# A change to a kernel

A Trainium2 kernel in raw Bass. Each change is traced through the code before it is run; then its result is given, and at the end why.

## The inputs

The reference program's inputs, by name, type and shape:

~~~text
L0_attn_a_x: float32 [8, 512, 256]
L0_attn_a_Wq: float32 [512, 256]
L0_attn_a_Wkv_down: float32 [64, 256]
L0_attn_a_Wk_up: float32 [512, 64]
L0_attn_a_Wv_up: float32 [512, 64]
L0_attn_a_Wo: float32 [256, 512]
L0_attn_b_w_qkv: float32 [256, 768]
L0_attn_b_b_qkv: float32 [768]
L0_attn_b_w_out: float32 [256, 256]
L0_attn_b_b_out: float32 [256]
L0_ffn_wqkv: float32 [2, 256, 1536]
L0_ffn_q_scale: float32 [2, 64]
L0_ffn_k_scale: float32 [2, 64]
L0_ffn_wo: float32 [2, 512, 256]
L0_ffn_ln_g: float32 [2, 256]
L0_ffn_ln_b: float32 [2, 256]
L0_ffn_w1: float32 [2, 256, 1364]
L0_ffn_b1: float32 [2, 1364]
L0_ffn_w2: float32 [2, 682, 256]
L0_ffn_b2: float32 [2, 256]
~~~

## The kernel

This version passes the check below. Parts that the changes do not touch are left out, as marked.

~~~python
from contextlib import ExitStack
import numpy as np
import concourse.bass as bass
from concourse import mybir
F32 = mybir.dt.float32
ALU = mybir.AluOpType
ACT = mybir.ActivationFunctionType
AX = mybir.AxisListType.X
P = 128
SEQS, TOKENS, DIM = 8, 512, 256
TILES = TOKENS // P
FC = DIM // P
HEADS, HD = 8, 64
INNER = HEADS * HD
PAIRS = HEADS // 2
RANK = 64
BHEADS, BHD, BROW = 16, 16, 32
GROUPS = BHEADS * BROW // P
HID = int(DIM * 4 * 2 / 3)
HC = -(-HID // P)
HLAST = HID - (HC - 1) * P
DEPTH = 2
WINDOW = 128
EPS_LN, EPS_B = 1e-5, 1e-6
DEN_MIN, DEN_MAX = 1e-12, 2.0 ** 62
MASKED = -1e30
LOW = 3e38
EXP_TABLES = "natural_log_exp_and_others"
PLAN = [("a", 0), ("f", 0), ("f", 1), ("b", 0), ("f", 0), ("f", 1)]
UNITS = len(PLAN) * SEQS
BSTEPS = GROUPS * 4 * 2
def stage_of(u):
    return PLAN[u // SEQS][0]
def depth_of(u):
    return PLAN[u // SEQS][1]
STEPS = {"a": 2 * HEADS, "f": HEADS, "b": BSTEPS}
PER_OUT = {"a": 4, "f": 2, "b": 8}
ATT = [(u, k) for u in range(UNITS) for k in range(STEPS[stage_of(u)])]
def ring_slots():
    slots, before, last = {}, {}, {}
    n_prob = 0
    for n, (u, k) in enumerate(ATT):
        ring = 4 if stage_of(u) == "b" else 3
        names = {"prob": f"prob{n_prob % ring}", "st": f"st{n % 4}", "pt": f"pt{n % 2}"}
        n_prob += 1
        slots[u, k] = names
        before[u, k] = {kind: last.get(name) for kind, name in names.items()}
        for name in names.values():
            last[name] = (u, k)
    return slots, before
SLOTS, BEFORE = ring_slots()
ENGINE = {}
for _e, _kinds in {
        "PE": "xt qk vv spread aq lat ak av bqkv bk bq score bden bdot turn_a turn_b mix sel proj xt2 up_g up_h down",
        "ACT": "xt_c raw v_c q_c aq_c lat_c av_c bsq bk_c bq_c bnum bguess exp pt_a out olog gelu",
        "DVE": "bn_h nrm_h cos ss join k_c ak_c row bss bclip bmul low inv pt_b out_b res bn_f bn_f2 nrm_f xt2_c gate hid res2",
        "POOL": "rstd_h sin rn brow bias_b bclose mask wt rstd_f bias back rot pad_out pad_down pad_v",
        "SP": "load_in load_out load_rot load_up kept moved back_in store"}.items():
    for _k in _kinds.split():
        ENGINE[_k] = _e
B_COST = {"bclip": (0.15, 0.27), "bnum": (0.1, 0.27), "bguess": (0.25, 0.54), "bclose": (0.2, 0.6), "bmul": (0.4, 0.55),
          "exp": (0.45, 0.26), "turn_a": (0.05, 0.14), "turn_b": (0.05, 0.14), "pt_a": (0.12, 0.135),
          "pt_b": (0.12, 0.135), "mix": (0.1, 0.25), "mask": (0.8, 0.0)}
def cost(kind, u, i):
    st = stage_of(u)
    if kind in ("score", "mix") and st != "b":
        return 2.8 if i % 2 else 0.0
    if kind in B_COST and st == "b":
        return B_COST[kind][0] + B_COST[kind][1] * (i % 4 + 1)
    if kind in ("bden", "bdot"):
        return 0.25 + 0.23 * (i % 4 + 1)
    by_stage = {
        "low": {"a": 1.3, "f": 2.2}, "exp": {"a": 1.6, "f": 2.9}, "inv": {"a": 0.9, "f": 0.15}, "wt": {"a": 1.2, "f": 2.2},
        "turn_a": {"a": 0.6, "f": 0.6}, "turn_b": {"a": 0.6, "f": 0.45}, "pt_a": {"a": 0.65, "f": 0.65},
        "pt_b": {"a": 0.65, "f": 0.6}}
    if kind in by_stage:
        return by_stage[kind][st]
    flat = {"xt": 1.2, "qk": 3.6, "vv": 3.6, "spread": 1.2, "aq": 3.6, "lat": 1.8, "ak": 1.8, "av": 1.8, "bqkv": 2.7,
            "bk": 0.6, "bq": 0.6, "proj": 1.9, "xt2": 1.2, "up_g": 3.6, "up_h": 3.6, "down": 2.8,
            "xt_c": 1.3, "raw": 2.2, "v_c": 1.1, "q_c": 0.7, "aq_c": 1.1, "lat_c": 0.6, "av_c": 1.1, "bsq": 1.3,
            "bk_c": 0.65, "bq_c": 0.65, "out": 0.7, "olog": 1.4, "sel": 0.9, "out_b": 2.1,
            "gelu": 5.6, "bn_h": 2.4, "nrm_h": 1.3, "cos": 1.4, "ss": 1.5, "join": 2.7, "k_c": 0.65, "ak_c": 1.25,
            "row": 1.1, "bss": 0.9, "res": 1.3,
            "bn_f": 1.0, "bn_f2": 1.8, "nrm_f": 1.9, "xt2_c": 1.4, "gate": 1.5, "hid": 1.6, "res2": 1.3,
            "rstd_h": 1.2, "sin": 3.4, "rn": 3.4, "brow": 3.0, "bias_b": 2.5,
            "rstd_f": 1.2, "bias": 2.5, "back": 2.5, "rot": 4.0, "pad_out": 1.0, "pad_down": 0.3, "pad_v": 4.0}
    return flat.get(kind, 0.2)
LANDING = {"load_in": 9.0, "load_out": 6.0, "load_rot": 6.0, "load_up": 12.0, "kept": 5.0, "moved": 3.2, "back_in": 4.0}
def paired(u, k):
    return (u, k if stage_of(u) == "b" else k | 1)
def normed_before(u):
    return max([v for v in range(u) if stage_of(v) != "f" or depth_of(v) == 0], default=-1)
def parts_of(u):
    st, n, b = stage_of(u), u // SEQS, u % SEQS
    steps, out = STEPS[st], []
    final = (lambda k, i=0: (k, u, i))
    def put(kind, i, due, *follows):
        out.append((kind, i, due, [f for f in follows if f is not None]))
    def made():
        if n == 0:
            return None
        if PLAN[n - 1][0] != "f":
            return ("res", u - SEQS, 0)
        return ("back" if PLAN[n - 1][1] == DEPTH - 1 else "res2", u - SEQS, 0)
    def used(v):
        return ("mix", v, STEPS[stage_of(v)] - 1) if v >= 0 else None
# ... lines 107 to 160 left out
            put("spread", i, at + .05, final("join", i))
            put("q_c", i, at + .05, final("spread", i), used(u - 2))
            put("k_c", i, at + .05, final("spread", i), used(u - 2))
        for i in range(2):
            put("vv", i, h + .2 + .4 * i, final("xt_c"), ("load_in", n * SEQS, 0))
            put("v_c", i, h + .2 + .4 * i, final("vv", i), used(u - 2))
    else:
        for i in range(4):
            at = h + .08 + .22 * i
            put("bqkv", i, at, final("xt_c"), ("load_in", n * SEQS, 0))
            back2 = (u, i - 2) if i >= 2 else (u - 1, i + 2)
            back1 = (u, i - 1) if i >= 1 else (u - 1, 3)
            put("row", i, at, final("bqkv", i), ("brow", *back2), ("bsq", *back2), ("sin", u - 1, 3), ("cos", u - 1, 3))
            put("bsq", i, at, final("row", i), ("bss", *back1), ("ss", u - 1, 3), ("pad_v", 3 * SEQS + min(b, 1), 0),
                used(u - 2))
            put("bss", i, at, final("bsq", i), ("rn", u - 1, 3), ("brow", *back2))
            put("brow", i, at, final("row", i), final("bss", i), used(u - 2), ("pad_v", 3 * SEQS + min(b, 1), 0))
    for k in range(steps):
        old = BEFORE[u, k]
        at = u + k / steps
        turned = [("turn_a", *old["prob"]), ("turn_b", *old["prob"])] if old["prob"] else []
        scaled = [("wt", *old["st"]), ("inv", *old["st"]), ("exp", *old["st"])] if old["st"] else []
        mixed = [("mix", *paired(*old["pt"]))] if old["pt"] else []
        if st == "b":
            g = k // 8
            if k % 8 == 0:
                for kind in ("bk", "bq"):
                    put(kind, g, at - 4 / steps, final("brow", 3))
                    free = (u, 8 * (g - 1) - 1) if g >= 2 else (u - 1, 8 * (g + 3) - 1)
                    put(kind + "_c", g, at - 4 / steps, final(kind, g), ("bden", *free), ("bdot", *free),
                        ("down", u - 1, 3))
            put("bden", k, at, final("bk_c", g), final("bq_c", g))
            put("bdot", k, at, final("bk_c", g), final("bq_c", g))
            three = (u, k - 3) if k >= 3 else (u - 1, k + steps - 3)
            put("bclip", k, at, final("bden", k), ("bmul", *three), ("up_h", u - 1, 2))
            put("bnum", k, at, final("bdot", k), *turned, ("down", u - 1, 3))
            put("bguess", k, at + .5 / steps, final("bclip", k), ("bmul", *three), ("down", u - 1, 3),
                ("back", u - 1, 0))
            put("bclose", k, at + 1 / steps, final("bguess", k))
            put("bmul", k, at + 1.5 / steps, final("bclose", k), final("bnum", k), *scaled)
            late = 1.5 / steps
        else:
            if st == "f":
                put("score", k, at, final("q_c", 3), final("k_c", 3))
            else:
                put("score", k, at, final("aq_c", 1), final("ak_c", 1))
            put("low", k, at, final("score", k | 1), *scaled, *(turned if st == "f" else []))
            late = 0.0
        at += late
        put("exp", k, at + 1 / steps, final("bmul" if st == "b" else "low", k), *turned)
        if st == "b":
            put("mask", k, at + 1 / steps, final("exp", k))
            for side in "ab":
                put("turn_" + side, k, at + 2 / steps, final("mask", k))
                put("pt_" + side, k, at + 2 / steps, final("turn_" + side, k), *mixed)
            o_free = ("out", u, k // 8 - 1) if k >= 8 else ("out", u - 1, PAIRS - 1)
            put("mix", k, at + 3 / steps, final("pt_a", k), final("pt_b", k), final("bsq", 3), o_free)
            if k % 8 == 7:
                g = k // 8
                room = ("out_b", u, g - 1) if g else ("out_b", u - 1, PAIRS - 1)
                put("out", g, at + 3 / steps, final("mix", k), room, ("down", u - 1, 3))
                put("sel", g, at + 3 / steps, final("out", g))
                put("olog", g, at + 3 / steps, final("sel", g), room, ("down", u - 1, 3), ("nrm_f", u - 1, 0))
                put("out_b", g, at + 3 / steps, final("olog", g), ("proj", u - 1, 3))
            continue
        put("inv", k, at + 1 / steps, final("exp", k))
        put("wt", k, at + 1 / steps, final("inv", k))
        put("turn_a", k, at + 2 / steps, final("wt", k), final("inv", k))
        put("pt_a", k, at + 2 / steps, final("turn_a", k), *mixed)
        put("turn_b", k, at + 2 / steps, final("wt", k), final("inv", k))
# ... lines 231 to 270 left out
READERS = {"xt": ["xt_c"], "qk": ["raw"], "vv": ["v_c"], "spread": ["q_c", "k_c"], "aq": ["aq_c"], "lat": ["lat_c"],
           "ak": ["ak_c"], "av": ["av_c"], "bqkv": ["row"], "bk": ["bk_c"], "bq": ["bq_c"], "bden": ["bclip"],
           "bdot": ["bnum"], "score": ["low", "exp"], "turn_a": ["pt_a"], "turn_b": ["pt_b"], "sel": ["olog", "out_b"], "xt2": ["xt2_c"],
           "up_g": ["gate"], "up_h": ["hid"], "proj": ["res"], "down": ["res2"]}
def holder_of(part):
    kind, u, i = part
    if kind == "turn_b" and stage_of(u) == "b":
        return ("turn_a", u, i)
    return (kind, u, 0) if kind in ("proj", "down") else part
NARROW = ("bk", "bq", "turn_a", "turn_b", "sel")
HOP = 0.2
def ordered():
    parts, queues = {}, {}
    for u in range(UNITS):
        for kind, i, due, follows in parts_of(u):
            parts[kind, u, i] = (due, follows)
            queues.setdefault(kind, []).append((kind, u, i))
    heads = {kind: 0 for kind in queues}
    free_at = {e: 0.0 for e in ("PE", "ACT", "DVE", "POOL", "SP")}
    order = {e: [] for e in free_at}
    end, place, before = {}, {}, {}
    rings = {"wide": [None] * 3, "narrow": [None]}
    ready = {}
    def ready_at(part):
        if part not in ready:
            at = 0.0
            for f in parts[part][1]:
                if f in parts:
                    if f not in end:
                        return None
                    same = ENGINE[f[0]] == ENGINE[part[0]]
                    at = max(at, end[f] + (0.06 if same else HOP))
            kind, u, i = part
            for r in READERS.get(kind, ()):
                for f in parts.get((r, u, i), (0, ()))[1]:
                    if f in parts and f[0] != kind and f[0] not in READERS[kind]:
                        if f not in end:
                            return None
                        at = max(at, end[f] - cost(kind, u, i))
            ready[part] = at
        return ready[part]
    def buffer_at(part):
        kind, u, i = part
        if holder_of(part) != part:
            return (0.0, place[holder_of(part)]) if holder_of(part) in place else None
        ring = "narrow" if kind in NARROW and not (kind == "turn_a" and stage_of(u) == "b") else "wide"
        best = None
        for k, holder in enumerate(rings[ring]):
            at = 0.0
            if holder is not None:
                hk, hu, hi = holder
                last = [(r, hu, 0 if hk in ("proj", "down") else hi) for r in READERS[hk]]
                if hk == "turn_a" and stage_of(hu) == "b":
                    last.append(("pt_b", hu, hi))
                last = [r for r in last if r in parts]
                if any(r not in end for r in last):
                    continue
                at = max(end[r] for r in last) + HOP
            if best is None or at < best[0]:
                best = (at, f"{ring}{k}")
        return best
    left = len(parts)
    while left:
        pick = None
# ... lines 335 to 356 left out
        kind, u, i = part
# ... lines 358 to 371 left out
ORDER, PLACE, HELD, QUEUES = ordered()
NTH = {part: k + 1 for kind in QUEUES for k, part in enumerate(QUEUES[kind])}
def nth(kind, u, i=0):
    return NTH.get((kind, u, i), 0)
def local_span(t):
    return slice(256 * t + (P if t == 0 else 0), 256 * (t + 1))
class Gate:
    def __init__(self, eng):
        self.eng, self.seen = eng, {}
    def wait_ge(self, sem, value):
        if value > self.seen.get(id(sem), 0):
            self.seen[id(sem)] = value
            self.eng.wait_ge(sem, value)
class Signals:
    pass
SEMS = ("const zero bn_h var_h rstd_h nrm_h xt xt_c qk raw sq sin cos ss clip rn add join spread q_c k_c vv v_c "
# ... lines 388 to 391 left out
def build(nc, d):
    stack = ExitStack()
    with stack:
        def sb(name, *shape):
            return stack.enter_context(nc.sbuf_tensor(name, [P, *shape], F32))
        S = {name: stack.enter_context(nc.semaphore("s_" + name)) for name in SEMS}
        S_X = [stack.enter_context(nc.semaphore(f"s_x{b}")) for b in range(SEQS)]
        S_SAVED = [stack.enter_context(nc.semaphore(f"s_saved{b}")) for b in range(SEQS)]
# ... lines 400 to 410 left out
        ident = sb("ident", P)
# ... lines 412 to 427 left out
        turned = [sb(f"turned{s}", 2 * INNER) for s in range(2)]
# ... lines 429 to 435 left out
        prob = {f"prob{i}": sb(f"prob{i}", 2 * TOKENS) for i in range(3)}
# ... lines 437 to 443 left out
        q_rows = [b_hid[:, 512 * i:512 * i + 512] for i in range(2)]
        k_rows = [b_hid[:, 1024 + 512 * i:1536 + 512 * i] for i in range(2)]
# ... lines 446 to 448 left out
        wide = {f"wide{i}": stack.enter_context(nc.psum_tensor(f"wide{i}", [P, 1024], F32)) for i in range(3)}
        o_ps = stack.enter_context(nc.psum_tensor("o_ps", [P, 512], F32))
        turn_ps = stack.enter_context(nc.psum_tensor("turn_ps", [P, 512], F32))
        def rows4(a, t, lo, n):
            return a[:, :, t * P:(t + 1) * P].rearrange("p g (h e) -> p g h e", e=BROW)[:, :, :, lo:lo + n]
        def load_count(n, of):
            per = {"load_in": {"a": 4, "f": 1, "b": 2}, "load_out": {"a": 1, "f": 1, "b": 5}}[of]
            return 16 * sum(per[PLAN[k][0]] for k in range(n + 1))
        def f_count(n):
            return sum(PLAN[k][0] == "f" for k in range(n + 1))
        def resid_ready(gate, u):
            n, b = u // SEQS, u % SEQS
            if n == 0:
                gate.wait_ge(S_X[b], 16)
            elif PLAN[n - 1][0] != "f":
                gate.wait_ge(S["res"], nth("res", u - SEQS))
            elif PLAN[n - 1][1] == DEPTH - 1:
                gate.wait_ge(S["back"], nth("back", u - SEQS))
            else:
                gate.wait_ge(S["res2"], nth("res2", u - SEQS))
# ... lines 469 to 472 left out
        def low_count(u, i):
            return low_after[u, i]
        def psum_read(pe, part):
# ... lines 476 to 495 left out
            elif kind == "bk":
                pe.wait_ge(S["bk_c"], nth("bk_c", u, i))
            elif kind == "bq":
                pe.wait_ge(S["bq_c"], nth("bq_c", u, i))
            elif kind == "xt2":
                pe.wait_ge(S["xt2_c"], nth("xt2_c", u))
# ... lines 502 to 522 left out
            elif kind == "bden":
                pe.wait_ge(S["bclip"], nth("bclip", u, i))
            elif kind == "bdot":
                pe.wait_ge(S["bnum"], nth("bnum", u, i))
        def prob_free(gate, u, i):
            if BEFORE[u, i]["prob"]:
                gate.wait_ge(S["turn_a"], nth("turn_a", *BEFORE[u, i]["prob"]))
                gate.wait_ge(S["turn_b"], nth("turn_b", *BEFORE[u, i]["prob"]))
        def st_free(gate, u, i):
            if BEFORE[u, i]["st"]:
                v, j = BEFORE[u, i]["st"]
                if stage_of(v) == "b":
                    gate.wait_ge(S["exp"], nth("exp", v, j))
                else:
                    gate.wait_ge(S["wt"], nth("wt", v, j))
                if stage_of(v) == "a":
                    gate.wait_ge(S["wt_b"], nth("inv", v, j))
        def pt_free(gate, u, i):
            if BEFORE[u, i]["pt"]:
                gate.wait_ge(S["mix"], nth("mix", *paired(*BEFORE[u, i]["pt"])))
        def att_done(gate, u):
            if u >= 0:
                gate.wait_ge(S["mix"], nth("mix", u, STEPS[stage_of(u)] - 1))
        def x_t_read(gate, u):
            if u < 0:
                return
            if stage_of(u) == "a":
                gate.wait_ge(S["aq"], nth("aq", u, 1))
                gate.wait_ge(S["lat"], nth("lat", u))
            elif stage_of(u) == "b":
                gate.wait_ge(S["bqkv"], nth("bqkv", u, TILES - 1))
            else:
                gate.wait_ge(S["qk"], nth("qk", u, TILES - 1))
                gate.wait_ge(S["vv"], nth("vv", u, 1))
        def rows_free(gate, u, g):
            if g >= 2:
                gate.wait_ge(S["bden"], nth("bden", u, 8 * (g - 1) - 1))
                gate.wait_ge(S["bdot"], nth("bdot", u, 8 * (g - 1) - 1))
            elif u > 3 * SEQS:
                gate.wait_ge(S["bden"], nth("bden", u - 1, 8 * (g + 3) - 1))
                gate.wait_ge(S["bdot"], nth("bdot", u - 1, 8 * (g + 3) - 1))
            else:
                gate.wait_ge(S["down"], nth("down", u - 1, TILES - 1))
        def heads(a):
            return a.rearrange("p (h e) -> p h e", e=HD)
        def halves(a):
            return a.rearrange("p (h u e) -> p h u e", u=2, e=HD // 2)
        def two(a, n):
            return a.rearrange("p (k n) -> p k n", k=2)[:, :, n]
        block = stack.enter_context(nc.Block())
        @block.tensor
        def tensor_program(eng):
            pe = Gate(eng)
            def mm(out, lhsT, rhs, start, stop):
                return eng.matmul(out, lhsT, rhs, start=start, stop=stop, skip_group_check=True)
            def tr(out, in_):
                return eng.transpose(out, in_, ident[:, :])
            pe.wait_ge(S["const"], 16 * 5)
            for part in ORDER["PE"]:
                kind, u, i = part
                s, n, b = u % 2, u // SEQS, u % SEQS
                ps = wide.get(PLACE.get(part))
                if HELD.get(part):
                    psum_read(pe, HELD[part])
                if kind == "xt":
                    if stage_of(u) == "f" and depth_of(u):
                        resid_ready(pe, u)
                    else:
                        pe.wait_ge(S["nrm_h"], nth("nrm_h", u))
                    for c in range(FC):
                        for t in range(TILES):
                            src = resid[:, b, t, c * P:(c + 1) * P] if stage_of(u) == "f" else x_n[:, t, c * P:(c + 1) * P]
                            last = tr(ps[:, c * TOKENS + t * P:c * TOKENS + (t + 1) * P], src)
                    last.then_inc(S["xt"], 1)
                elif kind == "qk":
# ... lines 598 to 631 left out
                elif kind == "lat":
                    pe.wait_ge(S["xt_c"], nth("xt_c", u))
                    pe.wait_ge(S["load_in"], load_count(n, "load_in"))
                    for c in range(FC):
                        at = 1024 + c * RANK
                        last = mm(ps[0:RANK, 0:512], w_in[:, at:at + RANK], x_t[:, c, 1:1 + TOKENS],
                                  c == 0, c == FC - 1)
                    last.then_inc(S["lat"], 1)
                elif kind == "ak":
                    pe.wait_ge(S["lat_c"], nth("lat_c", u))
                    for k in range(2):
                        at = 1152 + (2 * i + k) * P
                        last = mm(ps[:, k * 512:(k + 1) * 512], w_in[0:RANK, at:at + P], latent[0:RANK, :], True, True)
                    last.then_inc(S["ak"], 1)
                elif kind == "av":
                    pe.wait_ge(S["lat_c"], nth("lat_c", u))
                    for k in range(2):
                        t = 2 * i + k
                        last = mm(ps[:, k * 512:(k + 1) * 512], latent[0:RANK, t * P:(t + 1) * P],
                                  w_in[0:RANK, 1664:2176], True, True)
                    last.then_inc(S["av"], 1)
                elif kind == "bqkv":
                    pe.wait_ge(S["xt_c"], nth("xt_c", u))
                    pe.wait_ge(S["load_in"], load_count(n, "load_in"))
                    for c in range(FC):
                        for lo, w in ((0, 512), (512, 256)):
                            at = c * 3 * DIM + lo
                            last = mm(ps[:, lo:lo + w], x_t[:, c, 1 + i * P:1 + (i + 1) * P], w_in[:, at:at + w],
                                      c == 0, c == FC - 1)
                    last.then_inc(S["bqkv"], 1)
                elif kind in ("bk", "bq"):
                    pe.wait_ge(S["brow"], nth("brow", u, TILES - 1))
                    src = (k_t if kind == "bk" else q_t)[s]
                    for t in range(TILES):
                        last = tr(turn_ps[:, t * P:(t + 1) * P], src[:, i, t * P:(t + 1) * P])
                    last.then_inc(S[kind], 1)
                elif kind == "score" and i % 2 == 0:
                    continue
                elif kind == "score" and stage_of(u) == "f":
                    pe.wait_ge(S["q_c"], nth("q_c", u, TILES - 1))
                    pe.wait_ge(S["k_c"], nth("k_c", u, TILES - 1))
                    for t in range(TILES):
                        for k in (0, 1):
                            r = slice(64 * k, 64 * k + 64)
                            last = mm(wide[PLACE["score", u, i - 1 + k]][:, local_span(t)],
                                      q_t[s][r, i // 2, t * P:(t + 1) * P],
                                      k_t[s][r, i // 2, P * max(t - 1, 0):(t + 1) * P], True, True)
                            if t == TILES - 1:
                                last.then_inc(S["score"], 1)
                elif kind == "score":
                    pe.wait_ge(S["aq_c"], nth("aq_c", u, 1))
                    pe.wait_ge(S["ak_c"], nth("ak_c", u, 1))
                    pair, half = i // 4, i // 2 % 2
                    for k in range(2):
                        t = 2 * half + k
                        for j in (0, 1):
                            r = slice(64 * j, 64 * j + 64)
                            last = mm(wide[PLACE["score", u, i - 1 + j]][:, k * 512:(k + 1) * 512],
                                      q_t[s][r, pair, t * P:(t + 1) * P], k_t[s][r, pair, :], True, True)
                            if k == 1:
                                last.then_inc(S["score"], 1)
                elif kind in ("bden", "bdot"):
                    g, t = i // 8, i % 4
                    pe.wait_ge(S["bk_c"], nth("bk_c", u, g))
                    pe.wait_ge(S["bq_c"], nth("bq_c", u, g))
                    for k in range(2):
                        r = 32 * (2 * (i // 4 % 2) + k)
                        rows = slice(r, r + BHD + (2 if kind == "bden" else 0))
                        last = mm(ps[:, 512 * k:512 * k + P * (t + 1)], q_rows[g % 2][rows, t * P:(t + 1) * P],
                                  k_rows[g % 2][rows, 0:P * (t + 1)], True, True)
                    last.then_inc(S[kind], 1)
                elif kind in ("turn_a", "turn_b") and stage_of(u) == "b":
                    pe.wait_ge(S["mask"], nth("mask", u, i))
                    at, to = (0, 0) if kind == "turn_a" else (P * (i % 4 + 1), 512)
                    for kb in range(i % 4 + 1):
                        last = mm(ps[:, to + kb * P:to + (kb + 1) * P], prob[SLOTS[u, i]["prob"]][:, at + kb * P:at + (kb + 1) * P],
                                  ident[:, :], True, True)
                    last.then_inc(S[kind], 1)
                elif kind in ("turn_a", "turn_b"):
                    pe.wait_ge(S["wt"], nth("wt", u, i))
                    if stage_of(u) == "a":
                        pe.wait_ge(S["wt_b"], nth("inv", u, i))
                    src = prob[SLOTS[u, i]["prob"]]
                    first = kind == "turn_a"
                    if stage_of(u) == "f":
                        for kb in (0, 1) if first else (2, 3):
                            for t in range(kb, min(kb + 2, TILES)):
                                col = 256 * t + (P if t == kb else 0)
                                at = 256 * (kb % 2) + P * (t - kb)
                                last = tr(turn_ps[:, at:at + P], src[:, col:col + P])
                    elif stage_of(u) == "a":
                        for kb in (0, 1) if first else (2, 3):
                            for k in range(2):
                                at = (kb % 2) * 256 + k * P
                                last = tr(turn_ps[:, at:at + P], src[:, k * 512 + kb * P:k * 512 + (kb + 1) * P])
                    last.then_inc(S[kind], 1)
                elif kind == "mix" and stage_of(u) != "b" and i % 2 == 0:
                    continue
                elif kind == "mix" and stage_of(u) == "b":
                    pe.wait_ge(S["pt_a"], nth("pt_a", u, i))
                    pe.wait_ge(S["pt_b"], nth("pt_b", u, i))
                    pe.wait_ge(S["out"], nth("out", u, i // 8) - 1)
                    pe.wait_ge(S["bv"], nth("bsq", u, TILES - 1))
                    pt, t = prob_t[SLOTS[u, i]["pt"]], i % 4
                    for kb in range(t + 1):
                        for k in range(2):
                            h = 2 * (i // 4) + k
                            r = BROW * (h % 4)
                            last = mm(o_ps[r:r + BROW, t * P:(t + 1) * P], v[s][:, kb, h * BROW:(h + 1) * BROW],
                                      pt[:, 512 * k + kb * P:512 * k + (kb + 1) * P], kb == t == 0, kb == t)
                    last.then_inc(S["mix"], 1)
# ... lines 743 to 771 left out
                elif kind == "sel":
                    pe.wait_ge(S["out"], nth("out", u, i))
                    mm(turn_ps[:, :], sum_rows[:, :], o_raw, True, True).then_inc(S["sel"], 1)
                elif kind == "proj":
                    if stage_of(u) == "b":
# ... lines 777 to 801 left out
                elif kind == "down":
# ... lines 803 to 805 left out
                    for m in range(HC):
                        last = mm(ps[:, i * DIM:(i + 1) * DIM], hid[:, m, i * P:(i + 1) * P], w_down[:, m, :],
                                  m == 0, m == HC - 1)
                    last.then_inc(S["down"], 1)
        @block.scalar
        def scalar_program(eng):
            act = Gate(eng)
            table = [None]
            def exp_tables():
                if table[0] != "exp":
                    table[0] = "exp"
                    eng.preload_act_table_set(EXP_TABLES)
            for part in ORDER["ACT"]:
# ... lines 819 to 838 left out
                elif kind == "v_c":
                    act.wait_ge(S["vv"], o)
                    att_done(act, u - 2)
                    eng.activation(v[s][:, 2 * i:2 * i + 2, :].rearrange("p t n -> p (t n)"),
                                   wide[PLACE["vv", u, i]][:, :], ACT.Copy).then_inc(S["v_c"], 1)
                elif kind == "q_c":
                    act.wait_ge(S["spread"], o)
# ... lines 846 to 849 left out
                elif kind == "aq_c":
                    act.wait_ge(S["aq"], o)
                    att_done(act, u - 2)
                    eng.activation(q_t[s][:, 2 * i:2 * i + 2, :].rearrange("p c n -> p (c n)"),
                                   wide[PLACE["aq", u, i]][:, :], ACT.Copy, scale=HD ** -0.5).then_inc(S["aq_c"], 1)
                elif kind == "lat_c":
                    act.wait_ge(S["lat"], o)
# ... lines 857 to 860 left out
                elif kind == "av_c":
                    act.wait_ge(S["av"], o)
                    att_done(act, u - 2)
                    eng.activation(v[s][:, 2 * i:2 * i + 2, :].rearrange("p t n -> p (t n)"),
                                   wide[PLACE["av", u, i]][:, :], ACT.Copy).then_inc(S["av_c"], 1)
                elif kind == "bsq":
                    act.wait_ge(S["row"], o)
# ... lines 868 to 876 left out
                elif kind == "bk_c":
                    act.wait_ge(S["bk"], o)
                    rows_free(act, u, i)
                    eng.activation(k_rows[i % 2], turn_ps[:, :], ACT.Copy).then_inc(S["bk_c"], 1)
                elif kind == "bq_c":
                    act.wait_ge(S["bq"], o)
                    rows_free(act, u, i)
                    eng.activation(q_rows[i % 2], turn_ps[:, :], ACT.Copy).then_inc(S["bq_c"], 1)
                elif kind == "bnum":
                    w = P * (i % 4 + 1)
                    exp_tables()
                    act.wait_ge(S["bdot"], o)
                    prob_free(act, u, i)
                    if u == 3 * SEQS:
                        act.wait_ge(S["down"], nth("down", u - 1, TILES - 1))
                    eng.activation(two(prob[SLOTS[u, i]["prob"]][:, 0:2 * w], slice(0, w)),
                                   two(wide[PLACE["bdot", u, i]][:, :], slice(0, w)), ACT.Square, scale=0.5
                                   ).then_inc(S["bnum"], 1)
                elif kind == "bguess":
                    den, inv = [a[(o - 1) % 3][:, 0:2 * P * (i % 4 + 1)] for a in (b_den, b_inv)]
                    exp_tables()
                    act.wait_ge(S["bclip"], o)
                    act.wait_ge(S["bmul"], o - 3)
                    if u == 3 * SEQS:
                        act.wait_ge(S["down"], nth("down", u - 1, TILES - 1))
                        act.wait_ge(S["back"], nth("back", u - 1))
                    eng.activation(inv, den, ACT.Ln).then_inc(S["bln"], 1)
# ... lines 904 to 924 left out
                elif kind == "exp":
                    pr, sm = prob[SLOTS[u, i]["prob"]], st[SLOTS[u, i]["st"]]
                    w = P * (i % 4 + 1)
                    exp_tables()
                    act.wait_ge(S["bmul"], nth("bmul", u, i))
                    eng.activation(sm[:, 0:2], sm[:, 8:10], ACT.Copy, scale=-1.0).then_inc(S["neg"], 1)
                    act.wait_ge(S["neg"], nth("bmul", u, i))
                    for k in range(2):
                        side = slice(k * w, k * w + w)
# ... lines 934 to 942 left out
                elif kind == "out":
                    act.wait_ge(S["mix"], nth("mix", u, PER_OUT[stage_of(u)] * (i + 1) - 1))
                    if stage_of(u) == "b":
                        act.wait_ge(S["out_b"], nth("out_b", u, i) - 1)
                        if u == 3 * SEQS:
                            act.wait_ge(S["down"], nth("down", u - 1, TILES - 1))
                        eng.activation(o_raw, o_ps[:, :], ACT.Copy).then_inc(S["out"], 1)
                    else:
                        act.wait_ge(S["proj"], nth("proj", u - 1, TILES - 1))
                        eng.activation(o_t[:, i, :], o_ps[:, :], ACT.Copy).then_inc(S["out"], 1)
                elif kind == "olog":
# ... lines 954 to 956 left out
                    if u == 3 * SEQS:
                        act.wait_ge(S["nrm_f"], nth("nrm_f", u - 1))
                    eng.activation(b_weight, turn_ps[:, :], ACT.Ln).then_inc(S["olog"], 1)
                    act.wait_ge(S["olog"], o)
                    eng.activation(b_weight, b_weight, ACT.Exp, scale=-1.0).then_inc(S["oexp"], 1)
# ... lines 962 to 967 left out
        def vector_program(eng):
            dve = Gate(eng)
            def eps_added(stat):
                var = stat[:, 64:64 + 2 * TILES].rearrange("p (t c) -> p t c", c=2)[:, :, 1]
                return eng.tensor_scalar(stat[:, 80:80 + TILES], var, EPS_LN, None, ALU.add)
            def normalised(dst, src, stat, t):
                return eng.tensor_scalar(dst, src, stat[:, 64 + 2 * t:65 + 2 * t], stat[:, 96 + t:97 + t],
                                         ALU.subtract, ALU.mult)
            for part in ORDER["DVE"]:
# ... lines 977 to 1035 left out
                elif kind == "ak_c":
                    dve.wait_ge(S["ak"], o)
                    att_done(dve, u - 2)
                    eng.tensor_copy(k_t[s][:, 2 * i:2 * i + 2, :].rearrange("p c n -> p (c n)"),
                                    wide[PLACE["ak", u, i]][:, :]).then_inc(S["ak_c"], 1)
                elif kind == "row":
                    row = raw[(o - 1) % 2]
# ... lines 1043 to 1059 left out
                elif kind == "bclip":
                    w = P * (i % 4 + 1)
                    den, ps = b_den[(o - 1) % 3][:, 0:2 * w], wide[PLACE["bden", u, i]]
                    dve.wait_ge(S["const"], 16 * 5)
                    dve.wait_ge(S["bden"], o)
                    dve.wait_ge(S["bmul"], o - 3)
                    if u == 3 * SEQS:
                        dve.wait_ge(S["up_h"], nth("up_h", u - 1, HC // 2 - 1))
                    if w > P:
                        eng.tensor_scalar(two(den, slice(0, w - P)), two(ps[:, :], slice(0, w - P)), DEN_MIN, DEN_MAX,
                                          ALU.max, ALU.min)
                    eng.scalar_tensor_tensor(out=two(den, slice(w - P, w)), in0=two(ps[:, :], slice(w - P, w)),
                                             scalar=DEN_MAX, in1=causal_floor[:, :].unsqueeze(1).to_broadcast([P, 2, P]),
                                             op0=ALU.min, op1=ALU.max).then_inc(S["bclip"], 1)
                elif kind == "bmul":
                    pr, sm = prob[SLOTS[u, i]["prob"]], st[SLOTS[u, i]["st"]]
# ... lines 1076 to 1083 left out
                    for k in range(2):
                        side = slice(k * w, k * w + w)
                        last = eng.tensor_tensor_reduce(pr[:, side], pr[:, side], inv[:, side], -1.0, -LOW, ALU.mult,
                                                        ALU.max, sm[:, 8 + k:9 + k])
                    last.then_inc(S["bmul"], 1)
                elif kind == "low" and stage_of(u) == "f":
                    pr, sm = prob[SLOTS[u, i]["prob"]], st[SLOTS[u, i]["st"]]
# ... lines 1091 to 1099 left out
                elif kind == "low" and stage_of(u) == "a":
# ... lines 1101 to 1103 left out
                    eng.tensor_reduce(sm[:, 0:2], wide[PLACE["score", u, i]][:, :].rearrange("p (t n) -> p t n", t=2), AX,
                                      ALU.max, negate=True).then_inc(S["low"], 1)
                elif kind == "inv":
                    sm = st[SLOTS[u, i]["st"]]
# ... lines 1108 to 1123 left out
                elif kind == "out_b":
                    dve.wait_ge(S["oexp"], o)
                    dve.wait_ge(S["proj"], nth("proj", u - 1, TILES - 1))
                    eng.tensor_tensor(o_t[:, i, :], turn_ps[:, :], b_weight, ALU.mult).then_inc(S["osum"], 1)
                    dve.wait_ge(S["osum"], 2 * o - 1)
                    eng.scalar_tensor_tensor(out=b_weight, in0=o_t[:, i, :], scalar=2.0, in1=b_weight, op0=ALU.subtract,
# ... lines 1130 to 1133 left out
                elif kind == "res":
                    dst = resid[:, b].rearrange("p t f -> p (t f)")
                    dve.wait_ge(S["proj"], nth("proj", u, TILES - 1))
                    if stage_of(u) == "b":
                        dve.wait_ge(S["bias_b"], nth("bias_b", u))
                    eng.tensor_tensor(dst, wide[PLACE["proj", u, 0]][:, :], dst, ALU.add).then_inc(S["res"], 1)
                elif kind == "bn_f":
                    dve.wait_ge(S["res"], nth("res", u))
# ... lines 1142 to 1163 left out
                elif kind == "xt2_c":
# ... lines 1165 to 1167 left out
                    dve.wait_ge(S["up_g"], nth("up_g", u - 1, HC // 2 - 1))
                    dve.wait_ge(S["up_h"], nth("up_h", u - 1, HC // 2 - 1))
                    for c in range(FC):
                        last = eng.tensor_scalar(x_t2[:, c, :], ps[:, c * TOKENS:(c + 1) * TOKENS], ln_gb[:, 0, c:c + 1],
                                                 ln_gb[:, 1, c:c + 1], ALU.mult, ALU.add)
                    last.then_inc(S["xt2_c"], 1)
                elif kind == "gate":
                    ps = wide[PLACE["up_g", u, i]]
                    dve.wait_ge(S["up_g"], o)
                    dve.wait_ge(S["down"], nth("down", u - 1, TILES - 1))
                    dve.wait_ge(S["zero"], 2)
                    if u == 4 * SEQS:
                        dve.wait_ge(S["bden"], nth("bden", u - 1, BSTEPS - 1))
                        dve.wait_ge(S["bdot"], nth("bdot", u - 1, BSTEPS - 1))
                    for k in range(2):
                        m = 2 * i + k
# ... lines 1184 to 1187 left out
                elif kind == "hid":
                    ps = wide[PLACE["up_h", u, i]]
                    dve.wait_ge(S["up_h"], o)
                    dve.wait_ge(S["gelu"], nth("gelu", u))
                    for k in range(2):
# ... lines 1193 to 1198 left out
                elif kind == "res2":
                    dst = resid[:, b].rearrange("p t f -> p (t f)")
                    dve.wait_ge(S["down"], nth("down", u, TILES - 1))
                    dve.wait_ge(S["bias"], nth("bias", u))
                    eng.tensor_tensor(dst, wide[PLACE["down", u, 0]][:, :], dst, ALU.add).then_inc(S["res2"], 1)
        @block.gpsimd
        def gpsimd_program(eng):
# ... lines 1206 to 1314 left out
        def sync_program(eng):
            sp = Gate(eng)
            def dma(dst, src):
                return eng.dma_start(dst, src, allow_slow_non_contiguous=True)
            def over(a, c):
                return a.rearrange("p (c n) -> p c n", c=c)
            def rows_of(a):
                return a.rearrange("(c p) n -> p c n", p=P)
            dma(resid[:, 0], d["x"][0].rearrange("(t p) f -> p t f", p=P)).then_inc(S_X[0], 16)
            dma(ident[:, :], d["ident"]).then_inc(S["const"], 16)
            dma(local_mask[:, :], d["local_mask"]).then_inc(S["const"], 16)
            dma(causal_floor[:, :], d["causal_floor"]).then_inc(S["const"], 16)
            dma(causal_ones[:, :], d["causal_ones"]).then_inc(S["const"], 16)
            dma(sum_rows[:, :], d["sum_rows"]).then_inc(S["const"], 16)
            for part in ORDER["SP"]:
# ... lines 1330 to 1378 left out
                elif kind == "load_up":
                    if depth:
                        sp.wait_ge(S["down"], nth("down", u - 1, TILES - 1))
                        sp.wait_ge(S["hid"], nth("hid", u - 1, HC // 2 - 1))
                        sp.wait_ge(S["bias"], nth("bias", u - 1))
# ... lines 1384 to 1420 left out
def o_before(part):
    return NTH[part] - 1
# ... lines 1423 to 1445 left out
def kernel(**inputs):
# ... lines 1447 to 1461 left out
    d = {k[3:]: nc.dram_tensor(k, v.shape, F32, kind="ExternalInput").ap() for k, v in arrays.items()}
    d["out"] = nc.dram_tensor("out", (SEQS, TOKENS, DIM), F32, kind="ExternalOutput").ap()
    d["kept"] = nc.dram_tensor("kept", (SEQS, P, TILES * DIM), F32).ap()
# ... lines 1465 to 1468 left out
~~~

## The check

Each version is built for the chip and then run in the instruction-level simulator with its race detector on. The run must end, and the outputs must be finite and agree with the reference within bounds. A version can fail by a data race, a semaphore race, a deadlock, NaN or inf, wrong values, a read of memory that it has not written, or a refusal by the build. The simulator fills memory that was never written with NaN and refuses most reads of bytes that still belong to an earlier tile.

## Change 1, to the kernel above

~~~diff
--- before.py
+++ after.py
@@ -68,7 +68,7 @@
     if kind in B_COST and st == "b":
         return B_COST[kind][0] + B_COST[kind][1] * (i % 4 + 1)
     if kind in ("bden", "bdot"):
-        return 0.25 + 0.23 * (i % 4 + 1)
+        return 0.1 + 0.28 * (i % 4 + 1) if kind == "bdot" else 0.0
     by_stage = {
         "low": {"a": 1.3, "f": 2.2}, "exp": {"a": 1.6, "f": 2.9}, "inv": {"a": 0.9, "f": 0.15}, "wt": {"a": 1.2, "f": 2.2},
         "turn_a": {"a": 0.6, "f": 0.6}, "turn_b": {"a": 0.6, "f": 0.45}, "pt_a": {"a": 0.65, "f": 0.65},
@@ -182,15 +182,14 @@
         scaled = [("wt", *old["st"]), ("inv", *old["st"]), ("exp", *old["st"])] if old["st"] else []
         mixed = [("mix", *paired(*old["pt"]))] if old["pt"] else []
         if st == "b":
-            g = k // 8
-            if k % 8 == 0:
+            g = k // 4
+            if k % 4 == 0:
                 for kind in ("bk", "bq"):
                     put(kind, g, at - 4 / steps, final("brow", 3))
-                    free = (u, 8 * (g - 1) - 1) if g >= 2 else (u - 1, 8 * (g + 3) - 1)
-                    put(kind + "_c", g, at - 4 / steps, final(kind, g), ("bden", *free), ("bdot", *free),
-                        ("down", u - 1, 3))
+                    free = (u, 4 * (g - 1) - 1) if g >= 2 else (u - 1, 4 * (g + 7) - 1)
+                    put(kind + "_c", g, at - 4 / steps, final(kind, g), ("bdot", *free), ("down", u - 1, 3))
             put("bden", k, at, final("bk_c", g), final("bq_c", g))
-            put("bdot", k, at, final("bk_c", g), final("bq_c", g))
+            put("bdot", k, at, final("bk_c", g), final("bq_c", g), final("bden", k))
             three = (u, k - 3) if k >= 3 else (u - 1, k + steps - 3)
             put("bclip", k, at, final("bden", k), ("bmul", *three), ("up_h", u - 1, 2))
             put("bnum", k, at, final("bdot", k), *turned, ("down", u - 1, 3))
@@ -556,11 +555,9 @@
                 gate.wait_ge(S["vv"], nth("vv", u, 1))
         def rows_free(gate, u, g):
             if g >= 2:
-                gate.wait_ge(S["bden"], nth("bden", u, 8 * (g - 1) - 1))
-                gate.wait_ge(S["bdot"], nth("bdot", u, 8 * (g - 1) - 1))
+                gate.wait_ge(S["bdot"], nth("bdot", u, 4 * (g - 1) - 1))
             elif u > 3 * SEQS:
-                gate.wait_ge(S["bden"], nth("bden", u - 1, 8 * (g + 3) - 1))
-                gate.wait_ge(S["bdot"], nth("bdot", u - 1, 8 * (g + 3) - 1))
+                gate.wait_ge(S["bdot"], nth("bdot", u - 1, 4 * (g + 7) - 1))
             else:
                 gate.wait_ge(S["down"], nth("down", u - 1, TILES - 1))
         def heads(a):
@@ -663,7 +660,10 @@
                     pe.wait_ge(S["brow"], nth("brow", u, TILES - 1))
                     src = (k_t if kind == "bk" else q_t)[s]
                     for t in range(TILES):
-                        last = tr(turn_ps[:, t * P:(t + 1) * P], src[:, i, t * P:(t + 1) * P])
+                        for r in range(4):
+                            at = t * P + BROW * (2 * (i % 2) + r // 2)
+                            last = mm(turn_ps[r * BROW:(r + 1) * BROW, t * P:(t + 1) * P], src[:, i // 2, at:at + BROW],
+                                      ident[:, :], True, True)
                     last.then_inc(S[kind], 1)
                 elif kind == "score" and i % 2 == 0:
                     continue
@@ -690,22 +690,25 @@
                                       q_t[s][r, pair, t * P:(t + 1) * P], k_t[s][r, pair, :], True, True)
                             if k == 1:
                                 last.then_inc(S["score"], 1)
-                elif kind in ("bden", "bdot"):
-                    g, t = i // 8, i % 4
+                elif kind == "bden":
+                    continue
+                elif kind == "bdot":
+                    g, t = i // 4, i % 4
                     pe.wait_ge(S["bk_c"], nth("bk_c", u, g))
                     pe.wait_ge(S["bq_c"], nth("bq_c", u, g))
-                    for k in range(2):
-                        r = 32 * (2 * (i // 4 % 2) + k)
-                        rows = slice(r, r + BHD + (2 if kind == "bden" else 0))
-                        last = mm(ps[:, 512 * k:512 * k + P * (t + 1)], q_rows[g % 2][rows, t * P:(t + 1) * P],
-                                  k_rows[g % 2][rows, 0:P * (t + 1)], True, True)
-                    last.then_inc(S[kind], 1)
+                    for what in ("bden", "bdot"):
+                        for k in range(2):
+                            r = 2 * BROW * k + (BROW if what == "bdot" else 0)
+                            rows = slice(r, r + BHD + (2 if what == "bden" else 0))
+                            last = mm(wide[PLACE[what, u, i]][:, 512 * k:512 * k + P * (t + 1)],
+                                      q_rows[g % 2][rows, t * P:(t + 1) * P], k_rows[g % 2][rows, 0:P * (t + 1)], True, True)
+                        last.then_inc(S[what], 1)
                 elif kind in ("turn_a", "turn_b") and stage_of(u) == "b":
                     pe.wait_ge(S["mask"], nth("mask", u, i))
                     at, to = (0, 0) if kind == "turn_a" else (P * (i % 4 + 1), 512)
                     for kb in range(i % 4 + 1):
-                        last = mm(ps[:, to + kb * P:to + (kb + 1) * P], prob[SLOTS[u, i]["prob"]][:, at + kb * P:at + (kb + 1) * P],
-                                  ident[:, :], True, True)
+                        last = tr(ps[:, to + kb * P:to + (kb + 1) * P],
+                                  prob[SLOTS[u, i]["prob"]][:, at + kb * P:at + (kb + 1) * P])
                     last.then_inc(S[kind], 1)
                 elif kind in ("turn_a", "turn_b"):
                     pe.wait_ge(S["wt"], nth("wt", u, i))
~~~

### Trace

1. Hunks in order.
   - `cost`: `bden` becomes 0.0 and `bdot` becomes 0.1 + 0.28(t+1).
   - `parts_of`: `g = k // 4`, the `free` indices, the `bden` follow of `bk_c`/`bq_c` is removed, and `bdot` now follows `bden`.
   - `rows_free`: its `bden` waits are removed and its `bdot` indices change.
   - `bk`/`bq`: transposes into `turn_ps` become 32-column matmuls against `ident`.
   - `bden` issues no matmul and no increment at its own position on PE; `bdot` emits both products and both increments.
   - Stage-b `turn_a`/`turn_b`: matmul becomes `tr` into a wide buffer.

2. Group counts. GROUPS = 16·32/128 = 4, so BSTEPS = 32. With `g = k // 4`, g runs 0..7 and eight `bk` and eight `bq` parts exist per unit. `QUEUES` and `NTH` are built from `parts_of`, so the counts follow. `src[:, i // 2, ...]` gives blocks 0,0,1,1,2,2,3,3, within the four blocks indexed before.

3. Row layout. For group i, `at = t * P + BROW * (2 * (i % 2) + r // 2)`.
   - Group 0: r = 0,1 copy head 0 to rows 0..31 and 32..63; r = 2,3 copy head 1 to rows 64..95 and 96..127.
   - Group 3: block 1, offsets 64 and 96, heads 6 and 7.
   - Group 7: block 3, offsets 64 and 96, heads 14 and 15.
   
   `mix` uses `h = 2 * (i // 4) + k`, which is 2g + k, so the heads agree. `bden` reads rows 64k..64k+17 and `bdot` reads 64k+32..64k+47; both hold head k.

4. Legality of the new matmul. `src[:, i // 2, at:at + BROW]` is [128,32] stationary, `ident` is [128,128] moving, and the output is [32,128] at partitions 0, 32, 64 or 96. The Trainium skill's TensorE page allows those start partitions as column tiles. Each call is a single group with start True, so a cleared quadrant bit costs no partial sum. Could unused columns poison used ones? Output row m sums only stationary column m, so columns stay separate. The bytes read are those the old transposes read. This closes.

5. Slot reuse of `q_rows`/`k_rows`. Group g replaces g−2, whose last step is 4(g−2)+3 = 4(g−1)−1: g = 2 waits for step 3, g = 7 for step 23. Across units, g = 0 waits for step 27 (group 6) and g = 1 for step 31 (group 7). The first unit still waits for `down`. Is the dropped `bden` wait needed? `bdot`'s increment is attached to a matmul issued after that step's `bden` matmuls, and the TensorE page states that matmuls start and complete in program order. The remaining wait covers both reads.

6. The transpose in `turn_a`/`turn_b`. Both forms yield the transpose of the same `prob` block in the same PSUM columns, fp32 in and out. t = 0 writes one block and t = 3 writes four, at 0..511 and 512..1023. Nothing accumulates. Values stand.

7. Emission of the joint products. The two k values go to separate 512-column banks. If `PLACE["bden"]` and `PLACE["bdot"]` differ, the row tiles 0, 64 and 32, 96 write four banks, so row tiles do not meet in a bank. Can the two places be equal, and what does the separated position of `bden` do?

8. Waits at the two positions. At the top of the PE loop: `if HELD.get(part): psum_read(pe, HELD[part])`. For `bden` this wait runs and then `continue` follows. No matmul is issued until the later `bdot` part. `psum_read` of a `bden` holder waits `S["bclip"]` at `nth("bclip", u, i)`, and `bclip` waits `S["bden"]` at o.

9. What the ordering believes. `put("bclip", k, at, final("bden", k), ...)` does not follow `bdot`. With `bden` costing 0.0, the model lets `bclip(k)` begin 0.2 after the `bden` position, although its input is really produced inside `bdot(k)`. The existing deferred `score` avoids this, since `low` follows `final("score", k | 1)`, the part that really issues. No such edge was added for `bclip`.

10. Buffer selection by hand. `buffer_at` skips a ring entry only if `any(r not in end for r in last)`. For a `bden` holder, `last` is `[bclip]`. Suppose `bden(k)` takes wide0 at T, while wide1 holds `bdot(k-1)` until `bnum(k-1)` and wide2 holds a stage-b `turn_a` until `pt_a` and `pt_b`. `bdot(k)` needs another wide entry. `bclip(k)` may be placed at T+0.2 and end, at i % 4 = 0, 0.42 later. Then wide0 is offered to `bdot(k)` at T+0.82. If that is the earliest, `HELD[bdot(k)]` is `bden(k)`. PE then waits for `bclip(k)` before issuing the `bden(k)` matmuls: a closed cycle.

11. Does any printed line exclude that choice? The `bdot` follows `bk_c`, `bq_c` and `bden` only. The `ready_at` loop over readers adds `bnum`'s follows: `turned` and `down`. These can delay `bdot(k)` beyond `bden(k)`, because `bden(k)` is gated by `bmul(k-3)` while `bdot(k)` also needs the turns of k−4 through the four-slot `prob` ring. They widen the gap. The pick and the recording of `HELD` in `ordered` are partly left out, so adjacency of the pair cannot be confirmed.

12. A second form of the cycle. Another PE part X placed between `bden(k)` and `bdot(k)` may take wide0 after modelled `bclip(k)`, or need a DVE result queued after `bclip(k)`, such as `pt_b` before `mix`. PE would stop at X, DVE at `bclip(k)`, and `bdot(k)` would never issue. Similarly `bden(k+1)` placed before `bdot(k)` could reuse `bden(k)`'s buffer and wait at its own position.

13. How often the situation can arise. Stage b has 8·32 = 256 steps. Each needs three wide holdings (`bden`, `bdot`, the shared turn) from three entries, so a free buffer for `bdot` at once after `bden` is not guaranteed. At the boundaries u = 24 and u = 32, f-stage parts compete for the same ring.

14. Other semaphores. `bden` still increments once per step, in k order, on the same engine. `bclip`'s `bden` wait counts remain right. No new increment from another engine meets them, so no semaphore race appears.

15. Weighing. Layout, heads, reuse distances and operand rules close. The unclosed place is that the model retires `bden` at its own position while the program issues it at `bdot`, with `bclip` tied only to the former. On the printed ring rule, PE can be made to wait for a reader of data it has not yet produced. Whether the fixed order realises this hangs on the omitted pick, but with three buffers and 256 steps it is more likely than not. The forecast is a deadlock, with a pass as the alternative if each pair stays adjacent with distinct buffers.

Verdict before the run: it deadlocks (chance of passing: 40 in 100).

### Result

The version deadlocked.

~~~text
DeadlockException: Deadlock detected!
simulate(): machine quiescent with 48 timeline(s) still parked — deadlock:
  core 0 I-23911: parked on SemWait { wait: SyncWait { sync_type: semaphore, id: 150, ant_name: Some("s_bclip"), wait_mode: sem_ge_imm, wait_value: Some(1), wait_reg: None }, receive_overhead_ns: 4 }
  core 0 I-35519: parked on SemWait { wait: SyncWait { sync_type: semaphore, id: 143, ant_name: Some("s_bden"), wait_mode: sem_ge_imm, wait_value: Some(1), wait_reg: None }, receive_overhead_ns: 7 }
  core 0 I-44458: parked on SemWait { wait: SyncWait { sync_type: semaphore, id: 153, ant_name: Some("s_bguess"), wait_mode: sem_ge_imm, wait_value: Some(1), wait_reg: None }, receive_overhead_ns: 35 }
  core 0 I-47059: parked on SemWait { wait: SyncWait { sync_type: semaphore, id: 171, ant_name: Some("s_res"), wait_mode: sem_ge_imm, wait_value: Some(25), wait_reg: None }, receive_overhead_ns: 0 }
[cut]
~~~

## Trying a fix

Steps 9, 10 and 12 found it: PE's s_bclip >= 1 can only name unit 24's first bclip, which waits s_bden >= 1, issued in the later bdot. This repair orders bclip after bdot, exempts bden's reader look-ahead, and prevents several open bdens filling the ring.

~~~diff
--- before.py
+++ after.py
@@ -189,8 +189,9 @@
                     free = (u, 4 * (g - 1) - 1) if g >= 2 else (u - 1, 4 * (g + 7) - 1)
                     put(kind + "_c", g, at - 4 / steps, final(kind, g), ("bdot", *free), ("down", u - 1, 3))
-            put("bden", k, at, final("bk_c", g), final("bq_c", g))
+            put("bden", k, at, final("bk_c", g), final("bq_c", g),
+                ("bdot", u, k - 1) if k else ("bdot", u - 1, steps - 1))
             put("bdot", k, at, final("bk_c", g), final("bq_c", g), final("bden", k))
             three = (u, k - 3) if k >= 3 else (u - 1, k + steps - 3)
-            put("bclip", k, at, final("bden", k), ("bmul", *three), ("up_h", u - 1, 2))
+            put("bclip", k, at, final("bdot", k), ("bmul", *three), ("up_h", u - 1, 2))
             put("bnum", k, at, final("bdot", k), *turned, ("down", u - 1, 3))
             put("bguess", k, at + .5 / steps, final("bclip", k), ("bmul", *three), ("down", u - 1, 3),
@@ -303,5 +304,5 @@
             for r in READERS.get(kind, ()):
                 for f in parts.get((r, u, i), (0, ()))[1]:
-                    if f in parts and f[0] != kind and f[0] not in READERS[kind]:
+                    if f in parts and f[0] != kind and f[0] not in READERS[kind] and (kind, f[0]) != ("bden", "bdot"):
                         if f not in end:
                             return None
~~~

The buffer of bden(k) cannot be offered again before bdot(k) is placed, so PE no longer waits for a reader of products it has not issued. Only one bden can be open, leaving two ring entries for the turns and bdot. The exemption avoids a circular look-ahead. The left-out pick could still strand an open bden or score half, and the new row layout has not yet run to its end; a pass is likely. Chance of passing: 80 in 100.

The patched version passed the check.

The run confirms that the planned order now closes without a cycle and that the values agree; the patched version was not run on a chip. It cures the fault and keeps the joint products. "PE's s_bclip >= 1" was a guess: `bguess` also waits `act.wait_ge(S["bclip"], o)`, with o = 1, and the message names no engine, so PE's own line may be among those cut. What is certain is `s_bden >= 1`: no `bdot` of unit 24 had completed its `bden` products. Putting `bden` after the previous `bdot` gives up early buffer reservation, and its need was not tested alone.

## Why change 1 failed

The rule is the code's: a plan is sure to be free of this cycle when each reader, and so the release of its buffer, follows, directly or through other parts, the part that really issues its producer. Without that, it hangs on the order that the left-out pick happens to give. Before the change PE issued `bden`'s matmuls and increment at `bden`'s own position, so `final("bden", k)` named the real producer. A chip would hang too (not run): the Trainium skill's page "Debugging Trainium Hangs" lists unsatisfiable semaphore waits as a cause.

The trace in hindsight. The forecast was right. Steps 8 and 9 decided it; steps 10 and 12 give forms that the cycle can take.

Step 11 misdescribes the pair that stuck. "the turns of k−4" is wrong at u = 24, k = 0: 256 earlier steps give slot 256 % 4 = 0, last held by step 255 (255 % 3 = 0), which is step 7 of u = 23. "`bden(k)` is gated by `bmul(k-3)`" is empty there, since u = 23 has no `bmul`. "They widen the gap" fails for `down`: `bk_c` already follows `down` of u = 23.

Step 10's occupants were supposed; for this pair no `bdot(k-1)` existed. Steps 11 and 12 leaned on the omitted pick. The runs settle that a cycle closed and that the patched version opens it, not which form it took.

To carry over. When a planned part becomes a `continue` and its work and increments move to a later part, check that every reader's dependency and buffer release in the planner follows the part that really issues.
